# Double-buffered prefetch of the x tile in the attention pass, with the SP load order and the DVE task places moved to suit

A Trainium2 kernel in raw Bass, reviewed for correctness before it was run.

## The reference

~~~python
import numpy as np
import jax
import jax.numpy as jnp
def _softmax(x, axis=-1):
    return jax.nn.softmax(x, axis=axis)
def _gelu(x):
    return jax.nn.gelu(x, approximate=True)
def _silu(x):
    return jax.nn.silu(x)
def _sigmoid(x):
    return jax.nn.sigmoid(x)
def _layernorm(x, axis=-1, eps=1e-05):
    m = jnp.mean(x, axis=axis, keepdims=True)
    v = jnp.var(x, axis=axis, keepdims=True)
    return (x - m) / jnp.sqrt(v + eps)
def _scatter_add(tgt, idx, src, axis=0):
    return tgt.at[idx].add(src)
def _segment_sum(src, seg, n):
    return jax.ops.segment_sum(src, seg, n)
kernel_name = 'mk_seq_preln_d1_jaxref_r4_6d8ef3'
def setup_inputs(seed: int=0):
    np.random.seed(seed)
    _w = jnp.asarray
    def _L0_attn_setup():
        import jax, jax.numpy as jnp
        import numpy as np
        D_MODEL = 512
        N_QUERY = 4
        N_HEAD = 8
        D_HEAD = D_MODEL // (N_QUERY * N_HEAD)
        D_KV = D_HEAD * N_HEAD
        BATCH, SEQ = (2, 512)
        key = jax.random.key(seed)
        ks = jax.random.split(key, 5)
        w_scale = 1.0 / np.sqrt(D_MODEL).astype(np.float32)
        x = jax.random.normal(ks[0], (BATCH, SEQ, D_MODEL), jnp.float32)
        Wq = jax.random.normal(ks[1], (D_MODEL, D_MODEL), jnp.float32) * w_scale
        Wk = jax.random.normal(ks[2], (D_KV, D_MODEL), jnp.float32) * w_scale
        Wv = jax.random.normal(ks[3], (D_KV, D_MODEL), jnp.float32) * w_scale
        memory = jax.random.normal(ks[4], (D_KV, D_KV), jnp.float32) * 0.02
        memory_norm = jnp.ones((D_KV, 1), jnp.float32)
        memory_weight = jnp.ones((1,), jnp.float32)
        return dict(x=x, Wq=Wq, Wk=Wk, Wv=Wv, memory=memory, memory_norm=memory_norm, memory_weight=memory_weight)
    _L0_attn_in = _L0_attn_setup()
    def _L0_ffn_setup():
        import jax, jax.numpy as jnp
        import numpy as np
        TOP_K = 4
        ROUTED_SCALE = 1.0
        NORM_TOPK = True
        B, S, H = (1, 512, 512)
        E, I = (16, 192)
        IS = 192
        key = jax.random.key(seed)
        ks = jax.random.split(key, 8)
        s = 0.02
        return {'hidden_states': jax.random.normal(ks[0], (B, S, H), jnp.float32), 'router_w': jax.random.normal(ks[1], (E, H), jnp.float32) * s, 'e_bias': jax.random.normal(ks[2], (E,), jnp.float32) * s, 'gate_up_proj': jax.random.normal(ks[3], (E, 2 * I, H), jnp.float32) * s, 'down_proj': jax.random.normal(ks[4], (E, H, I), jnp.float32) * s, 'shared_gate_w': jax.random.normal(ks[5], (IS, H), jnp.float32) * s, 'shared_up_w': jax.random.normal(ks[6], (IS, H), jnp.float32) * s, 'shared_down_w': jax.random.normal(ks[7], (H, IS), jnp.float32) * s}
    _L0_ffn_in = _L0_ffn_setup()
    _d = {'L0_attn_x': _L0_attn_in['x'], 'L0_attn_Wq': _L0_attn_in['Wq'], 'L0_attn_Wk': _L0_attn_in['Wk'], 'L0_attn_Wv': _L0_attn_in['Wv'], 'L0_attn_memory': _L0_attn_in['memory'], 'L0_attn_memory_norm': _L0_attn_in['memory_norm'], 'L0_attn_memory_weight': _L0_attn_in['memory_weight'], 'L0_ffn_router_w': _L0_ffn_in['router_w'], 'L0_ffn_e_bias': _L0_ffn_in['e_bias'], 'L0_ffn_gate_up_proj': _L0_ffn_in['gate_up_proj'], 'L0_ffn_down_proj': _L0_ffn_in['down_proj'], 'L0_ffn_shared_gate_w': _L0_ffn_in['shared_gate_w'], 'L0_ffn_shared_up_w': _L0_ffn_in['shared_up_w'], 'L0_ffn_shared_down_w': _L0_ffn_in['shared_down_w']}
    _x0 = _d['L0_attn_x']
    _d['L0_attn_x'] = jax.random.normal(jax.random.fold_in(jax.random.key(seed), 1), (8, 512, 512), dtype=_x0.dtype)
    del _x0
    return _d
def reference(L0_attn_x, L0_attn_Wq, L0_attn_Wk, L0_attn_Wv, L0_attn_memory, L0_attn_memory_norm, L0_attn_memory_weight, L0_ffn_router_w, L0_ffn_e_bias, L0_ffn_gate_up_proj, L0_ffn_down_proj, L0_ffn_shared_gate_w, L0_ffn_shared_up_w, L0_ffn_shared_down_w):
    def _L0_attn_ref(x, Wq, Wk, Wv, memory, memory_norm, memory_weight):
        import jax, jax.numpy as jnp
        import numpy as np
        D_MODEL = 512
        N_QUERY = 4
        N_HEAD = 8
        D_HEAD = D_MODEL // (N_QUERY * N_HEAD)
        D_KV = D_HEAD * N_HEAD
        BATCH, SEQ = (2, 512)
        b, s, d = x.shape
        q = x @ Wq.T
        k = x @ Wk.T
        v = x @ Wv.T
        qh = q.reshape(b, s, N_QUERY, N_HEAD, D_HEAD)
        kh = k.reshape(b, s, N_HEAD, D_HEAD)
        vh = v.reshape(b, s, N_HEAD, D_HEAD)
        scale = np.float32(1.0 / np.sqrt(np.float32(D_HEAD)))
        scores = jnp.einsum('bsqhd,bthd->bqhst', qh, kh) * scale
        probs = jax.nn.softmax(scores, axis=-1)
        a_dot = jnp.einsum('bqhst,bthd->bsqhd', probs, vh)
        a_dot = a_dot.reshape(b, s, N_QUERY * N_HEAD, D_HEAD)
        sigma_q = jax.nn.elu(q.reshape(b, s, N_QUERY, D_KV))
        a_mem = sigma_q @ memory / (sigma_q @ memory_norm)
        a_mem = a_mem.reshape(b, s, N_QUERY * N_HEAD, D_HEAD)
        w = jax.nn.sigmoid(memory_weight)
        out = a_dot * (1.0 - w) + a_mem * w
        return out.reshape(b, s, D_MODEL)
    def _L0_ffn_ref(hidden_states, router_w, e_bias, gate_up_proj, down_proj, shared_gate_w, shared_up_w, shared_down_w):
        import jax, jax.numpy as jnp
        import numpy as np
        TOP_K = 4
        ROUTED_SCALE = 1.0
        NORM_TOPK = True
        B, S, H = (1, 512, 512)
        E, I = (16, 192)
        IS = 192
        orig_shape = hidden_states.shape
        x = hidden_states.reshape(-1, orig_shape[-1])
        T = x.shape[0]
        scores = jax.nn.sigmoid(x @ router_w.T)
        _, topk_idx = jax.lax.top_k(scores + e_bias[None, :], TOP_K)
        topk_w = jnp.take_along_axis(scores, topk_idx, axis=1)
        if NORM_TOPK:
            topk_w = topk_w / (topk_w.sum(axis=-1, keepdims=True) + 1e-20)
        topk_w = topk_w * ROUTED_SCALE
        combine = jnp.zeros((T, E), x.dtype).at[jnp.arange(T)[:, None], topk_idx].add(topk_w)
        def step(acc, xs):
            gu_w, d_w, c = xs
            gu = x @ gu_w.T
            g, u = jnp.split(gu, 2, axis=1)
            y = jax.nn.silu(g) * u @ d_w.T
            return (acc + c[:, None] * y, None)
        routed, _ = jax.lax.scan(step, jnp.zeros_like(x), (gate_up_proj, down_proj, combine.T))
        shared = jax.nn.silu(x @ shared_gate_w.T) * (x @ shared_up_w.T) @ shared_down_w.T
        return (routed + shared).reshape(orig_shape)
    x = L0_attn_x
    x = x + _L0_attn_ref(_layernorm(x, axis=-1), L0_attn_Wq, L0_attn_Wk, L0_attn_Wv, L0_attn_memory, L0_attn_memory_norm, L0_attn_memory_weight)
    x = x + _L0_ffn_ref(_layernorm(x, axis=-1), L0_ffn_router_w, L0_ffn_e_bias, L0_ffn_gate_up_proj, L0_ffn_down_proj, L0_ffn_shared_gate_w, L0_ffn_shared_up_w, L0_ffn_shared_down_w)
    return x
_drawn_inputs = setup_inputs
def setup_inputs(seed=0):
    import zlib
    import numpy as np
    out = dict(_drawn_inputs(seed))
    spreads = {'L0_attn_memory_norm': (1.0, 0.2)}
    factors = {'L0_ffn_router_w': 4.583,
     'L0_ffn_e_bias': 8.0,
     'L0_ffn_gate_up_proj': 3.954,
     'L0_ffn_down_proj': 3.957,
     'L0_ffn_shared_gate_w': 3.002,
     'L0_ffn_shared_up_w': 2.937,
     'L0_ffn_shared_down_w': 2.939}
    for name, (base, spread) in spreads.items():
        noise = np.random.default_rng([zlib.crc32(name.encode()), seed]).standard_normal(out[name].shape)
        drawn = base * np.exp(spread * noise) if base else spread * noise
        out[name] = jnp.asarray(drawn.astype(out[name].dtype))
    for name, factor in factors.items():
        out[name] = (out[name] * factor).astype(out[name].dtype)
    return out
~~~

## The kernel before

This version passed the check below.

Parts that the change does not touch are left out, as marked.

~~~python
from contextlib import ExitStack
import numpy as np
import concourse.bass as bass
from concourse import mybir
ALU = mybir.AluOpType
ACT = mybir.ActivationFunctionType
F32 = mybir.dt.float32
BF16 = mybir.dt.bfloat16
U32 = mybir.dt.uint32
I32 = mybir.dt.int32
AX_X = mybir.AxisListType.X
P = 128
D = 512
DC = D // P
SEQ = 512
NQ = 4
NH = 8
DH = 16
UT = 256
EPS = 1e-5
E = 16
K = 4
I = 192
IR = I - P
PARTS = 3
ROWS = 6 * DH
MROWS = 2
SCALE = 1.0 / float(np.sqrt(np.float32(DH)))
def sizes(T):
    stride = T + P
    return stride, E * stride
def attention(nc, T, io, shared, keep, scratch):
    x, wq, wk, wv, memory, memory_norm, memory_weight, router_w, e_bias = io
    NU = T // UT
    ctx = ExitStack()
    def sb(name, shape, dt=F32):
        return ctx.enter_context(nc.sbuf_tensor(name, shape, dt))
    def sem(name):
        return ctx.enter_context(nc.semaphore(name))
    w_sb = sb("w_sb", [P, DC, D + 2 * P])
    mem_sb = sb("mem_sb", [P, P])
    memn_sb = sb("memn_sb", [P, 1])
    rw_sb = sb("rw_sb", [P, DC, E])
    eb_sb = sb("eb_sb", [P, E])
    identb = sb("identb", [P, P], BF16)
    before = sb("before", [P, P], BF16)
    ones = sb("ones", [P, P], BF16)
    gate = sb("gate", [P, 4])
    half = sb("half", [P, 2])
    x_sb = sb("x_sb", [P, 2, D])
    xn = sb("xn", [P, 2, D])
    xnT = sb("xnT", [P, DC, UT])
    stats = sb("stats", [P, 2, 6])
    mv = sb("mv", [P, 2, 2])
    rs = sb("rs", [P, 4, 2])
    qf = sb("qf", [P, NQ + 1, UT])
    rest = sb("rest", [P, NQ + 1, UT])
    parts = sb("parts", [P, NQ + 1, PARTS, UT], BF16)
    sg = sb("sg", [P, NQ, UT])
    sig = sb("sig", [P, NQ, UT])
    rn = sb("rn", [P, 2, 2, NQ])
    am = sb("am", [P, 2, D])
    v_all = sb("v_all", [P, T // P, P])
    qs = sb("qs", [P, 4, NQ, SEQ], BF16)
    ks = sb("ks", [P, 4, SEQ], BF16)
# ... lines 66 to 73 left out
    xm_sb = sb("xm_sb", [P, 2, D])
    x2 = sb("x2", [P, 2, D])
    xn2 = sb("xn2", [P, 2, D])
    xn2T = sb("xn2T", [P, DC, UT])
    stats2 = sb("stats2", [P, 2, 6])
    mv2 = sb("mv2", [P, 2, 2])
    rs2 = sb("rs2", [P, 4, 2])
    rt = sb("rt", [P, 3, 2, E])
    top8 = sb("top8", [P, 2, 8])
# ... lines 83 to 91 left out
    ps_max = ctx.enter_context(nc.psum_tensor("ps_max", [P, 2, 2, SEQ], F32))
    ps_exp = ctx.enter_context(nc.psum_tensor("ps_exp", [P, 2, SEQ], F32))
    ps_pv = ctx.enter_context(nc.psum_tensor("ps_pv", [P, SEQ], F32))
    ps_misc = ctx.enter_context(nc.psum_tensor("ps_misc", [P, SEQ], F32))
    misc_b = ps_misc[:, :].bitcast(BF16)
    identf, iota16, iotap, ebase, cnt, w_all, slot_all, e_all = (
        keep[k] for k in ("identf", "iota16", "iotap", "ebase", "cnt", "w_all", "slot_all", "e_all"))
    QK, XM, X2, XN2, XS = (scratch[k] for k in ("QK", "XM", "X2", "XN2", "XS"))
    STRIDE, ZERO_ROW = sizes(T)
# ... lines 101 to 106 left out
    s_gate = sem("s_gate")
    s_x = sem("s_x_loaded")
    s_bn = sem("s_bn")
    s_mv = sem("s_mean_var")
    s_rst = sem("s_rstd_steps")
    s_rstd = sem("s_rstd")
    s_xn = sem("s_xn")
    s_xnTp = sem("s_xnT_in_psum")
    s_xnT = sem("s_xnT")
# ... lines 116 to 148 left out
    s_x2st = sem("s_x2_xn2_stored")
    s_bn2 = sem("s_bn2")
    s_mv2 = sem("s_mean_var2")
    s_rst2 = sem("s_rstd2_steps")
    s_rstd2 = sem("s_rstd2")
    s_xn2 = sem("s_xn2")
    s_xn2Tp = sem("s_xn2T_in_psum")
    s_xn2T = sem("s_xn2T")
    s_lg = sem("s_logits")
    s_el = sem("s_exp_logits")
    s_rt = sem("s_router_steps")
    s_mkb = sem("s_chosen")
    s_rkp = sem("s_rank_in_psum")
    s_rt2 = sem("s_slot_steps")
    s_slot = sem("s_slots")
    s_sct = sem("s_scattered")
    s_spg = sem("s_sp_gate")
    s_plg = sem("s_pool_gate")
    s_dvg = sem("s_dve_gate")
    QK_DMAS = NH * 16
    STAGED = 9 * 16
    ROUTER = 13
    SLOTS = 6
    NB = NU
    PHASES = [(0, None, None, 1), (1, None, None, 1), (2, 0, None, 1), (3, 1, None, 2), (5, 3, 0, 1), (6, 4, 1, NU - 6),
              (None, NB - 2, NU - 5, 1), (None, NB - 1, NU - 4, 1), (None, NB, NU - 3, 1), (None, None, NU - 2, 2)]
    def phases(eng, body):
        for a0, b0, c0, repeats in PHASES:
            if repeats == 1:
                body(a0, b0, c0)
            else:
                with eng.Fori(0, repeats) as r:
                    body(*(None if i is None else r + i for i in (a0, b0, c0)))
    def heads_of(b):
        return [(k, 4 * b + k) for k in range(4)]
    MID, END = 0.0, 0.5
    def schedule(a, c, of_a, of_c):
        def at(place):
            for of, unit in ((of_a, a), (of_c, c)):
                for task in of.get(place, []) if unit is not None else []:
                    task()
        return at
    def alone(at):
        for e in range(16):
            at(e + MID)
            at(e + END)
    def runs(g, lo, hi):
        return lo <= g < hi if isinstance(g, int) else True
    NG = 4 * NB
    block = ctx.enter_context(nc.Block())
    @block.sync
    def _(sp):
        def wait(s, n):
            sp.wait_ge(s, n)
            sp.sem_inc(s_spg, 1)
        sp.dma_start(identf[:], scratch["c_identf"]).then_inc(s_const, 16)
        sp.dma_start(iota16[:], scratch["c_iota16"]).then_inc(s_const, 16)
        sp.dma_start(iotap[:], scratch["c_iotap"]).then_inc(s_const, 16)
        sp.dma_start(rest[:, 0, 0:P], scratch["c_before"]).then_inc(s_const, 16)
        sp.dma_start(gate[:, 0:1], memory_weight.partition_broadcast(P)).then_inc(s_const, 16)
        def store_xm(a):
            wait(s_am, 2 * a + 2)
            sp.dma_start(XM[bass.ds(a, 1)].rearrange("o t p d -> (o p) t d"), am[:]).then_inc(s_xmst, 16)
        def load_x(a):
            if not (isinstance(a, int) and a == 0):
                store_xm(a - 1)
            rows = x.rearrange("(u t p) d -> p u t d", p=P, t=2)
            sp.dma_start(x_sb[:], rows[:, bass.ds(a, 1), :, :]).then_inc(s_x, 16)
        def stage_head(b, k, g):
            if not (isinstance(g, int) and g < 4):
                wait(s_sc, 16 * g - 48)
            if k == 0:
                wait(s_qk, QK_DMAS * 2 * (b // 2) + 2 * QK_DMAS)
            src = QK[bass.ds(b, 1), k]
            q = src[:, 0:NQ].rearrange("o q r t -> (o r) q t")
            kk = src[:, NQ].rearrange("o r t -> (o r) t")
            for to, n in ((0, 3), (3, 2), (5, 1)):
                sp.dma_start(qs[to * DH:(to + n) * DH, k], q[0:n * DH]).then_inc(s_stage[k], 16)
            for to, part in enumerate((0, 0, 0, 1, 1, 2)):
                sp.dma_start(ks[to * DH:(to + 1) * DH, k], kk[part * DH:(part + 1) * DH]).then_inc(s_stage[k], 16)
        def max_rows(g, k):
            wait(s_mT, g + 1)
            for part in range(MROWS):
                sp.dma_start(qs[ROWS + part:ROWS + part + 1, k].rearrange("p q (s j) -> p (q s) j", j=P),
                             mT[16 * part:16 * part + 16, k % 2]).then_inc(s_mrow[k], 16)
        def loads(a, b, c):
            if a is not None:
                load_x(a)
            elif isinstance(b, int) and b == NB - 2:
                store_xm(NU - 1)
            if c is not None:
                if not (isinstance(c, int) and c == 0):
                    wait(s_x2, 2 * c)
                wait(s_xmst, 16 * c + 16)
                sp.dma_start(xm_sb[:], XM[bass.ds(c, 1)].rearrange("o t p d -> (o p) t d")).then_inc(s_xml, 16)
        def body(a, b, c):
            if b is not None:
                for k, g in heads_of(b):
                    if k == 1:
                        loads(a, b, c)
                    if runs(g, 0, NG):
                        stage_head(b, k, g)
                    if runs(g, 2, NG + 2):
                        max_rows(g - 2, (k + 2) % 4)
            else:
                loads(a, b, c)
            if c is not None:
                wait(s_x2, 2 * c + 2)
                sp.dma_start(X2[bass.ds(c, 1)].rearrange("o t p d -> (o p) t d"), x2[:]).then_inc(s_x2st, 16)
                wait(s_xn2, 2 * c + 2)
                sp.dma_start(XN2[bass.ds(c, 1)].rearrange("o t p d -> (o p) t d"), xn2[:]).then_inc(s_x2st, 16)
        sp.dma_start(w_sb[:, :, 0:D], wq).then_inc(s_w, 16)
        sp.dma_start(w_sb[:, :, D:D + P], wk).then_inc(s_w, 16)
        sp.dma_start(w_sb[:, :, D + P:], wv).then_inc(s_w, 16)
        sp.dma_start(mem_sb[:], memory).then_inc(s_w, 16)
        sp.dma_start(memn_sb[:], memory_norm).then_inc(s_w, 16)
        sp.dma_start(rw_sb[:], router_w).then_inc(s_eb, 16)
        sp.dma_start(eb_sb[:], e_bias.partition_broadcast(P)).then_inc(s_eb, 16)
        sp.dma_start(ebase[:], scratch["c_ebase"]).then_inc(s_eb, 16)
        for k in ("sgu", "sdn", "sdnr"):
            sp.dma_start(keep[k][:], shared[k]).then_inc(s_ws, 16)
        phases(sp, body)
        sp.wait_ge(s_ws, 48)
        sp.wait_ge(s_x2st, 32 * NU)
    @block.gpsimd
    def _(pool):
        def wait(s, n):
            pool.wait_ge(s, n)
            pool.sem_inc(s_plg, 1)
        def copy(out, in_):
            return pool.tensor_scalar(out, in_, 1.0, 0.0, ALU.mult, ALU.add)
        pool.memset(half[:], -0.5).then_inc(s_cstp, 1)
        pool.memset(vs[:], 0.0).then_inc(s_cstp, 1)
        pool.wait_ge(s_cstp, 2)
        pool.memset(vs[:, :, :, DH:DH + 1], 1.0).then_inc(s_cstp, 1)
        pool.wait_ge(s_cstp, 3)
        def rstd(u, mv_, rs_, ready, steps, done):
            wait(ready, 2 * u + 2)
            var = mv_[:, :, 1]
            pool.tensor_scalar(rs_[:, 0, :], var, 1.0, EPS, ALU.mult, ALU.add).then_inc(steps, 1)
            wait(steps, 5 * u + 1)
            pool.tensor_tensor(rs_[:, 1, :], rs_[:, 0, :], half[:], ALU.pow).then_inc(steps, 1)
            wait(steps, 5 * u + 2)
            pool.tensor_tensor(rs_[:, 2, :], rs_[:, 0, :], rs_[:, 1, :], ALU.mult).then_inc(steps, 1)
            wait(steps, 5 * u + 3)
            pool.tensor_tensor(rs_[:, 2, :], rs_[:, 2, :], rs_[:, 1, :], ALU.mult).then_inc(steps, 1)
            wait(steps, 5 * u + 4)
            pool.tensor_scalar(rs_[:, 2, :], rs_[:, 2, :], -0.5, 1.5, ALU.mult, ALU.add).then_inc(steps, 1)
            wait(steps, 5 * u + 5)
            pool.tensor_tensor(rs_[:, 3, :], rs_[:, 1, :], rs_[:, 2, :], ALU.mult).then_inc(done, 1)
        def split(a):
            wait(s_qf, 3 * a + 3)
# ... lines 301 to 303 left out
            wait(s_split, 3 * a + 1)
            pool.tensor_tensor(rest[:], qf[:], parts[:, :, 0], ALU.subtract).then_inc(s_split, 1)
            wait(s_split, 3 * a + 2)
            copy(parts[:, :, 1], rest[:]).then_inc(s_split, 1)
            wait(s_split, 3 * a + 3)
            pool.tensor_tensor(parts[:, :, 2], rest[:], parts[:, :, 1], ALU.subtract).then_inc(s_parts, 1)
        def store_split(a):
            wait(s_parts, a + 1)
            for h in range(NH):
                dst = QK[bass.ds(2 * (a // 2) + h // 4, 1), h % 4].rearrange("o q (s d) t -> (o d) (q s) t", d=DH)
                pool.dma_start(dst[:, :, bass.ds((a % 2) * UT, UT)],
                               parts[h * DH:(h + 1) * DH].rearrange("p q s t -> p (q s) t")).then_inc(s_qk, 16)
        def stage_v(b, k, g):
            if not (isinstance(g, int) and g < 4):
                wait(s_pv, 4 * g - 12)
            if k == 0:
                wait(s_v, 2 * (b // 2) + 2)
            src = v_all[:, bass.ds((b // 2) * 4, 4), bass.ds((b % 2) * 4 * DH + k * DH, DH)]
            pool.tensor_copy(vs[:, k, :, 0:DH], src).then_inc(s_vs, 1)
        def scatter(c):
            wait(s_slot, c + 1)
            wait(s_xn2, 2 * c + 2)
            for t in range(2):
                for j in range(K):
                    at = slot_now[:, t, j:j + 1]
                    pool.indirect_dma_start(XS, bass.IndirectOffsetOnAxis(ap=at, axis=0), xn2[:, t], None).then_inc(s_sct, 16)
        def body(a, b, c):
            def head_v(k):
                if b is not None and runs(4 * b + k, 0, NG):
                    stage_v(b, k, 4 * b + k)
            head_v(0)
            head_v(1)
            if a is not None:
                rstd(a, mv, rs, s_mv, s_rst, s_rstd)
            if c is not None:
                rstd(c, mv2, rs2, s_mv2, s_rst2, s_rstd2)
            head_v(2)
            if a is not None:
                split(a)
            head_v(3)
            if a is not None:
                store_split(a)
            if c is not None:
                scatter(c)
        phases(pool, body)
        pool.wait_ge(s_sct, NU * 2 * K * 16)
    @block.scalar
    def _(act):
        act.wait_ge(s_const, 16 * 5)
        act.activation(gate[:, 1:2], gate[:, 0:1], ACT.Exp, scale=-1.0).then_inc(s_gate, 1)
        def body(a, b, c):
            def xnT_out(t):
                act.wait_ge(s_xnTp, 2 * a + t + 1)
                act.activation(xnT[:, :, t * P:(t + 1) * P], ps_misc[:, :].rearrange("p (c t) -> p c t", c=DC),
                               ACT.Copy).then_inc(s_xnT, 1)
            def q_out(j):
                act.wait_ge(s_proj, 3 * a + j + 1)
                if j == 0 and not (isinstance(a, int) and a == 0):
                    act.wait_ge(s_parts, a)
                    act.wait_ge(s_sig, a)
                act.activation(qf[:, 2 * j:2 * j + 2], ps_misc[:, :].rearrange("p (q t) -> p q t", q=2),
                               ACT.Copy).then_inc(s_qf, 1)
            def kv_out():
                act.wait_ge(s_proj, 3 * a + 3)
                act.activation(v_all[:, bass.ds(2 * a, 2)], ps_misc[:, UT:].rearrange("p (t f) -> p t f", t=2),
                               ACT.Copy).then_inc(s_v, 1)
                act.activation(qf[:, NQ], ps_misc[:, 0:UT], ACT.Copy).then_inc(s_qf, 1)
            def exp_q():
                act.wait_ge(s_qf, 3 * a + 3)
                act.activation(sg[:], qf[:, 0:NQ], ACT.Exp).then_inc(s_eq, 1)
            def xn2T_out(t):
                act.wait_ge(s_xn2Tp, 2 * c + t + 1)
                act.activation(xn2T[:, :, t * P:(t + 1) * P], ps_misc[:, :].rearrange("p (c t) -> p c t", c=DC),
                               ACT.Copy).then_inc(s_xn2T, 1)
            def exp_logits():
                act.wait_ge(s_lg, c + 1)
                act.activation(rt[:, 0], ps_misc[:, 0:2 * E].rearrange("p (t e) -> p t e", t=2), ACT.Exp,
                               scale=-1.0).then_inc(s_el, 1)
            at = schedule(a, c, {5: [lambda: xnT_out(0)], 6: [lambda: xnT_out(1)], 7: [lambda: q_out(0)],
                                 8: [lambda: q_out(1)], 9: [kv_out, exp_q]},
                          {7 + END: [lambda: xn2T_out(0)], 8 + END: [lambda: xn2T_out(1)], 10: [exp_logits]})
            def exps(g, s, qs_):
                for q in qs_:
# ... lines 387 to 396 left out
            def mT_out(g, k):
# ... lines 398 to 401 left out
                act.activation(mT[:, (k + 1) % 2], misc_b[0:32, 0:P], ACT.Copy).then_inc(s_mT, 1)
            if b is None:
                alone(at)
                return
            for k, g in heads_of(b):
                for s in range(4):
                    if runs(g, 2, NG + 2):
                        exps(g, s, (0, 1))
                    at(4 * k + s + MID)
                    if runs(g, 2, NG + 2):
                        exps(g, s, (2, 3))
                    at(4 * k + s + END)
                    if s == 0 and runs(g, 3, NG + 3):
                        oT_out(g)
# ... lines 416 to 419 left out
    def _(dve):
# ... lines 421 to 426 left out
        dve.reciprocal(gate[:, 1:2], gate[:, 2:3]).then_inc(s_gate, 1)
        dve.wait_ge(s_gate, 3)
        dve.tensor_scalar(gate[:, 3:4], gate[:, 1:2], -1.0, 1.0, ALU.mult, ALU.add).then_inc(s_gate, 1)
        dve.wait_ge(s_gate, 4)
        dve.wait_ge(s_cst, 3)
        dve.wait_ge(s_eb, 48)
        dve.wait_ge(s_const, 16 * 5)
        dve.tensor_copy(identb[:], identf[:]).then_inc(s_cst, 1)
        dve.tensor_copy(before[:], rest[:, 0, 0:P]).then_inc(s_cst, 1)
        dve.sem_inc(s_misc, 1)
        def gated(s, n):
            dve.wait_ge(s, n)
            dve.sem_inc(s_dvg, 1)
        def body(a, b, c):
            def stats_of(u, t, src, st, mv_, bn, done):
                dve.bn_stats(st[:, t], src[:, t]).then_inc(bn, 1)
                gated(bn, 2 * u + t + 1)
                dve.bn_aggr(mv_[:, t], st[:, t]).then_inc(done, 1)
            def normalise(u, t, src, out, mv_, rs_, ready, done):
                dve.wait_ge(ready, u + 1)
                dve.tensor_scalar(out[:, t], src[:, t], mv_[:, t, 0:1], rs_[:, 3, t:t + 1], ALU.subtract,
                                  ALU.mult).then_inc(done, 1)
            def a_stats(t):
                gated(s_x, 16 * a + 16)
                stats_of(a, t, x_sb, stats, mv, s_bn, s_mv)
            def a_norm(t):
                if not (isinstance(a, int) and a == 0):
                    dve.wait_ge(s_xnTp, 2 * a)
                normalise(a, t, x_sb, xn, mv, rs, s_rstd, s_xn)
            def a_elu(step):
                if step == 0:
                    dve.wait_ge(s_eq, a + 1)
                    dve.tensor_scalar(sg[:], sg[:], 1.0, -1.0, ALU.min, ALU.add).then_inc(s_eq1, 1)
                else:
                    dve.wait_ge(s_eq1, a + 1)
                    dve.tensor_tensor(sig[:], qf[:, 0:NQ], sg[:], ALU.max).then_inc(s_sig, 1)
            def mem_norm():
                dve.wait_ge(s_den, a + 1)
                dve.reciprocal(rn[:, 0], ps_misc[:, 0:2 * NQ].rearrange("p (t q) -> p t q", t=2)).then_inc(s_rn, 1)
                dve.wait_ge(s_rn, 2 * a + 1)
                dve.tensor_scalar(rn[:, 1], rn[:, 0], gate[:, 1:2], None, ALU.mult).then_inc(s_rn, 1)
            def mem_out(t):
                dve.wait_ge(s_rn, 2 * a + 2)
                dve.wait_ge(s_amp, 2 * a + t + 1)
                if t == 0 and not (isinstance(a, int) and a == 0):
                    dve.wait_ge(s_xmst, 16 * a)
                for q in range(NQ):
                    f = slice(q * P, (q + 1) * P)
                    last = dve.scalar_tensor_tensor(am[:, t, f], ps_misc[:, f], rn[:, 1, t, q:q + 1], x_sb[:, t, f],
                                                    ALU.mult, ALU.add)
                last.then_inc(s_am, 1)
            def c_residual(t):
                dve.wait_ge(s_xml, 16 * c + 16)
                dve.wait_ge(s_o, 8 * (c // 2) + 8)
                if not (isinstance(c, int) and c == 0):
                    dve.wait_ge(s_x2st, 32 * c)
                for hf in range(2):
                    ring = (2 * (c // 2) + hf) % 8
                    o = o_all[:, bass.ds(ring, 1), bass.ds((2 * (c % 2) + t) * NQ, NQ)].rearrange("p r q h d -> p (r q) (h d)")
                    x4 = x2[:, t].rearrange("p (q v f) -> p q v f", q=NQ, v=2)[:, :, hf]
                    m4 = xm_sb[:, t].rearrange("p (q v f) -> p q v f", q=NQ, v=2)[:, :, hf]
                    last = dve.scalar_tensor_tensor(x4, o, gate[:, 3:4], m4, ALU.mult, ALU.add)
                last.then_inc(s_x2, 1)
            def c_stats(t):
                gated(s_x2, 2 * c + t + 1)
                stats_of(c, t, x2, stats2, mv2, s_bn2, s_mv2)
            def c_norm(t):
                if not (isinstance(c, int) and c == 0):
                    dve.wait_ge(s_sct, 2 * K * 16 * c)
                    dve.wait_ge(s_xn2Tp, 2 * c)
                normalise(c, t, x2, xn2, mv2, rs2, s_rstd2, s_xn2)
            def link(ins, n):
                ins.then_inc(s_rt, 1)
                gated(s_rt, ROUTER * c + n)
            def router():
                dve.wait_ge(s_el, c + 1)
                link(dve.tensor_scalar(rt[:, 2], rt[:, 0], 1.0, None, ALU.add), 1)
                link(dve.reciprocal(rt[:, 1], rt[:, 2]), 2)
                link(dve.tensor_tensor(rt[:, 2], rt[:, 1], eb_sb[:, :].unsqueeze(1).to_broadcast([P, 2, E]), ALU.add), 3)
            def best():
                for t in range(2):
                    link(dve.max(top8[:, t], rt[:, 2, t]), 4 + t)
                for t in range(2):
                    link(dve.max_index(idx8[:, t], top8[:, t], rt[:, 2, t]), 6 + t)
            def chosen():
                link(dve.tensor_copy(idxf[:], idx8[:, :, 0:K]), 8)
# ... lines 513 to 524 left out
            def ranks_of():
                link2(dve.reciprocal(wk4[:, 2, :, 0:1], wk4[:, 1, :, 1:2]), 1)
                link2(dve.tensor_tensor(w_all[:, bass.ds(2 * c, 2)], wk4[:, 0], wk4[:, 2, :, 0:1].to_broadcast([P, 2, K]),
                                       ALU.mult), 2)
                dve.wait_ge(s_rkp, c + 1)
                ranks = ps_misc[:, 0:3 * E].rearrange("p (t e) -> p t e", e=E)
                link2(dve.tensor_tensor(rk[:, 0], ranks[:, 0:2], cnt[:, 0].unsqueeze(1).to_broadcast([P, 2, E]), ALU.add), 3)
                dve.tensor_tensor(cnt[:, 0], ranks[:, 2], cnt[:, 0], ALU.add).then_inc(s_misc, 1)
            def slots():
                link2(dve.tensor_tensor(rk[:, 1], rk[:, 0], ebase[:, :].unsqueeze(1).to_broadcast([P, 2, E]), ALU.add), 4)
                link2(dve.tensor_tensor(mw[:], mk[:], rk[:, 1].unsqueeze(2).to_broadcast([P, 2, K, E]), ALU.mult), 5)
                link2(dve.tensor_reduce(slotf[:], mw[:], AX_X, ALU.add), 6)
                if not (isinstance(c, int) and c == 0):
                    dve.wait_ge(s_sct, 2 * K * 16 * c)
                dve.tensor_copy(slot_all[:, bass.ds(2 * c, 2)], slotf[:])
                dve.tensor_copy(e_all[:, bass.ds(2 * c, 2)], idxf[:])
                dve.tensor_copy(slot_now[:], slotf[:]).then_inc(s_slot, 1)
            at = schedule(a, c, {1: [lambda: a_stats(0)], 1 + END: [lambda: a_stats(1)], 4: [lambda: a_norm(0)],
                                 4 + END: [lambda: a_norm(1)], 9 + END: [lambda: a_elu(0)], 10: [lambda: a_elu(1)],
                                 11: [mem_norm], 12: [lambda: mem_out(0)], 15: [lambda: mem_out(1)]},
                          {0: [lambda: c_residual(0)], 0 + END: [lambda: c_residual(1)], 2: [lambda: c_stats(0)],
                           2 + END: [lambda: c_stats(1)], 5: [lambda: c_norm(0)], 5 + END: [lambda: c_norm(1)],
                           10 + END: [router], 11: [best], 11 + END: [chosen], 12 + END: [weights], 13: [ranks_of],
                           13 + END: [slots]})
            def split_max(g, k):
                dve.wait_ge(s_maxd, 8 * g)
                j = (k + 1) % 2
                if not (isinstance(g, int) and g < 3):
                    dve.wait_ge(s_mTp, g - 2)
                dve.tensor_scalar(mb[:, j, 0], mx[:, j], -1.0, None, ALU.mult).then_inc(s_mh, 1)
                dve.wait_ge(s_mh, g)
                dve.scalar_tensor_tensor(mb[:, j, 1], mx[:, j], -1.0, mb[:, j, 0], ALU.mult, ALU.subtract).then_inc(s_mb, 1)
            def maxima(g, k, s, p):
                dve.wait_ge(s_maxp, 8 * g + 2 * s + p + 1)
                dve.tensor_reduce(mx[:, k % 2, 4 * s + 2 * p:4 * s + 2 * p + 2], ps_max[:, p], AX_X,
                                  ALU.max).then_inc(s_maxd, 1)
            def o_out(g, k):
                v = ps_misc[:, :].rearrange("p (n e) -> p n e", e=32)
                dve.wait_ge(s_otp, g - 2)
                dve.reciprocal(rec[:, :].unsqueeze(2), v[:, :, DH:DH + 1]).then_inc(s_rec, 1)
                dve.wait_ge(s_rec, g - 2)
                kk = (k + 1) % 4
                bb = b if k == 3 else b - 1
                dve.tensor_tensor(o_all[:, bass.ds(bb % 8, 1), :, kk].rearrange("p r n d -> p (r n) d"), v[:, :, 0:DH],
                                  rec[:, :].unsqueeze(2).to_broadcast([P, 16, DH]), ALU.mult).then_inc(s_o, 1)
            if b is None:
                alone(at)
                return
            for k, g in heads_of(b):
                for s in range(4):
                    if s == 0 and runs(g, 1, NG + 1):
                        split_max(g, k)
                    if runs(g, 0, NG):
                        maxima(g, k, s, 0)
                    at(4 * k + s + MID)
                    if runs(g, 0, NG):
                        maxima(g, k, s, 1)
                    at(4 * k + s + END)
                    if s == 2 and runs(g, 3, NG + 3):
                        o_out(g, k)
        phases(dve, body)
    @block.tensor
    def _(pe):
# ... lines 588 to 591 left out
        def body(a, b, c):
# ... lines 593 to 595 left out
            def set_free(s, n):
                last_use[:] = [(s, n)]
            def transposes(src, t, ready, n, done):
                pe.wait_ge(ready, n)
                for i in range(DC):
                    mm = pe.transpose(ps_misc[:, i * P:(i + 1) * P], src[:, t, i * P:(i + 1) * P], identf[:])
                mm.then_inc(done, 1)
            def a_T(t):
                free_misc()
                transposes(xn, t, s_xn, 2 * a + t + 1, s_xnTp)
                set_free(s_xnT, 2 * a + t + 1)
            def a_q(j):
                free_misc()
                pe.wait_ge(s_xnT, 2 * a + 2)
                for q in range(2):
                    o = (2 * j + q) * P
                    for i in range(DC):
                        mm = pe.matmul(ps_misc[:, q * UT:(q + 1) * UT], w_sb[:, i, o:o + P], xnT[:, i], start=(i == 0),
                                       stop=(i == DC - 1))
                mm.then_inc(s_proj, 1)
                set_free(s_qf, 3 * a + j + 1)
            def a_kv():
                free_misc()
                for i in range(DC):
                    pe.matmul(ps_misc[:, 0:UT], w_sb[:, i, D:D + P], xnT[:, i], start=(i == 0), stop=(i == DC - 1))
                for t in range(2):
                    for i in range(DC):
                        mm = pe.matmul(ps_misc[:, UT + t * P:UT + (t + 1) * P], xnT[:, i, t * P:(t + 1) * P],
                                       w_sb[:, i, D + P:D + 2 * P], start=(i == 0), stop=(i == DC - 1))
                mm.then_inc(s_proj, 1)
                set_free(s_qf, 3 * a + 3)
            def a_den():
                free_misc()
                pe.wait_ge(s_sig, a + 1)
                for t in range(2):
                    for q in range(NQ):
                        mm = pe.matmul(ps_misc[:, t * NQ + q:t * NQ + q + 1], sig[:, q, t * P:(t + 1) * P], memn_sb[:],
                                       start=True, stop=True)
                mm.then_inc(s_den, 1)
                set_free(s_rn, 2 * a + 1)
            def a_mem(t):
                free_misc()
                for q in range(NQ):
                    mm = pe.matmul(ps_misc[:, q * P:(q + 1) * P], sig[:, q, t * P:(t + 1) * P], mem_sb[:], start=True,
                                   stop=True)
                mm.then_inc(s_amp, 1)
                set_free(s_am, 2 * a + t + 1)
            def c_T(t):
                free_misc()
                transposes(xn2, t, s_xn2, 2 * c + t + 1, s_xn2Tp)
                set_free(s_xn2T, 2 * c + t + 1)
            def c_logits():
                free_misc()
                pe.wait_ge(s_xn2T, 2 * c + 2)
                for t in range(2):
                    for i in range(DC):
                        mm = pe.matmul(ps_misc[:, t * E:(t + 1) * E], xn2T[:, i, t * P:(t + 1) * P], rw_sb[:, i],
                                       start=(i == 0), stop=(i == DC - 1))
                mm.then_inc(s_lg, 1)
                set_free(s_el, c + 1)
            def c_rank():
                free_misc()
                pe.wait_ge(s_mkb, c + 1)
                for to, terms in enumerate((((before, 0),), ((before, 1), (ones, 0)), ((ones, 0), (ones, 1)))):
                    for n, (m, t) in enumerate(terms):
                        mm = pe.matmul(ps_misc[:, to * E:(to + 1) * E], m[:], mkb[:, t], start=(n == 0),
                                       stop=(n == len(terms) - 1))
                mm.then_inc(s_rkp, 1)
# ... lines 664 to 739 left out
def feed_forward(nc, T, io, keep, scratch, out):
    wts_w, dnr_w = io
    NT = T // P
    NR = NT * K + E
    NS0 = 4
    R0, R1 = NS0, NS0 + NR
    NTILES = NT + NR
    LATE = 2
    NREST = NT - (NTILES - R1 - LATE)
    RING = 4
    W = DC * 2 * I + D
    SUMS = 2 * K
    STRIDE, ZERO_ROW = sizes(T)
    ctx = ExitStack()
    def sb(name, shape, dt=F32):
        return ctx.enter_context(nc.sbuf_tensor(name, shape, dt))
    def sem(name):
        return ctx.enter_context(nc.semaphore(name))
# ... lines 758 to 788 left out
    ps_x = ctx.enter_context(nc.psum_tensor("ps_x", [P, 2, DC, P], F32))
    ps_gu = ctx.enter_context(nc.psum_tensor("ps_gu", [P, 2, D], F32))
    ps_h = ctx.enter_context(nc.psum_tensor("ps_h", [P, 2, DC, P], F32))
    ps_y = ctx.enter_context(nc.psum_tensor("ps_y", [P, 2, D], F32))
# ... lines 793 to 819 left out
    SHARED, ROUTED = 0, 1
# ... lines 821 to 831 left out
    RUNS = [(h, SHARED, False, 1, 1) for h in range(H0)] + \
# ... lines 833 to 858 left out
    def _(sp):
        def wait(s, n):
            sp.wait_ge(s, n)
            sp.sem_inc(s_spg, 1)
        def load_x(tile):
            after(wait, s_xp, tile.n - 1)
            if tile.kind == SHARED:
                sp.dma_start(xt[:, tile.p], rows_of(XN2, tile.t)).then_inc(s_x[tile.p], 16)
            else:
                row = sp.value_load(tab[0:1, 0, bass.ds(tile.j, 1)], min_val=0, max_val=ZERO_ROW)
                sp.dma_start(xt[:, tile.p], XS[bass.ds(row, P)]).then_inc(s_x[tile.p], 16)
        def load_x2(tile):
            after(wait, s_y, tile.n - 1)
            sp.dma_start(x2t[:, tile.p], rows_of(X2, tile.t)).then_inc(s_x2[tile.p], 16)
        def store_out(n):
            wait(s_sum, SUMS * n + SUMS)
            sp.dma_start(rows_of(out, n), acc[:, bass.ds(n, 1)].rearrange("p o d -> p (o d)")).then_inc(s_out, 16)
        first = [Tile(0, p).of(SHARED, False, p) for p in range(2)]
        load_x(first[0])
# ... lines 878 to 899 left out
    def _(pool):
# ... lines 901 to 903 left out
        def load_weights(e, i):
            pool.dma_start(wts_sb[:, bass.ds(e, 1)], wts_w[:, bass.ds(e, 1)]).then_inc(s_wr[i], 16)
            if i == 0:
                pool.dma_start(dnr_sb[:, bass.ds(e // 2, 1)], dnr_w[:, bass.ds(e // 2, 1)]).then_inc(s_wr[i], 16)
        def weights_ready(h, i):
            wait(s_wr[i], (32 if i == 0 else 16) * (h + 1))
# ... lines 910 to 962 left out
    def _(dve):
# ... lines 964 to 1021 left out
        def hidden(tile):
# ... lines 1023 to 1031 left out
            else:
                last = dve.tensor_tensor(h[:, 0:I], up, gs[:, tile.p], ALU.mult)
            last.then_inc(s_h, 1)
        def y_sum(tile):
            dve.wait_ge(s_yp, tile.n + 1)
# ... lines 1037 to 1043 left out
        def want(n, ring):
            dve.tensor_copy(at_now[:, ring], at_all[:, bass.ds(K * n, K)]).then_inc(s_at, 1)
        def combine(n, ring, more):
            if isinstance(n, int) and n < NS0:
# ... lines 1048 to 1091 left out
    def _(pe):
        def transpose_x(tile):
            pe.wait_ge(s_x[tile.p], 16 * tile.h + 16)
            after(pe.wait_ge, s_xT, tile.n - 1)
            for i in range(DC):
# ... lines 1097 to 1151 left out
INPUTS = ["wq", "wk", "wv", "memory", "memory_norm", "memory_weight", "router_w", "e_bias"]
def build(nc, T, a, out):
    stride, zero_row = sizes(T)
    NU, NT = T // UT, T // P
    def dram(name, shape, dt=F32):
        return nc.dram_tensor(name, shape, dt).ap()
# ... lines 1158 to 1174 left out
def constants(T):
# ... lines 1176 to 1180 left out
    return {
        "c_identf": np.eye(P, dtype=np.float32),
        "c_before": (i[:, None] < i[None, :]).astype(np.float32),
        "c_iota16": np.tile(np.arange(E, dtype=np.float32), (P, 1)),
        "c_iotap": i[:, None].astype(np.float32),
        "c_ebase": np.tile(np.arange(E, dtype=np.float32) * stride, (P, 1)),
        "c_jrow": np.tile(jrow.astype(np.float32), (P, 1, 1)),
    }
def kept(nc, ctx, T):
    def sb(name, shape, dt=F32):
        return ctx.enter_context(nc.sbuf_tensor(name, shape, dt))
# ... lines 1192 to 1195 left out
def kernel(L0_attn_x, L0_attn_Wq, L0_attn_Wk, L0_attn_Wv, L0_attn_memory, L0_attn_memory_norm, L0_attn_memory_weight,
# ... lines 1197 to 1199 left out
    from concourse.bass_utils import run_bass_kernel_spmd
    def chunks(w, rows=P):
        w = np.asarray(w)
        return np.ascontiguousarray(w.reshape(w.shape[0] // rows, rows, -1).transpose(1, 0, 2))
    x = np.asarray(L0_attn_x)
    B, S, _ = x.shape
    T = B * S
# ... lines 1207 to 1228 left out
    a = {k: nc.dram_tensor(f"in_{k}", v.shape, mybir.dt.from_np(v.dtype), kind="ExternalInput").ap() for k, v in arrays.items()}
    out = nc.dram_tensor("out", [B, S, D], F32, kind="ExternalOutput").ap()
# ... lines 1231 to 1234 left out
~~~

## The change

The x tile gets a second slot, so that the load for unit a+1 is issued during unit a instead of at the start of the unit that needs it. `load_x(0)` goes out ahead of the weight loads, and each later load follows the store of the unit whose slot it takes over. The statistics of x move to the first place of the trip, since their data should already be there. The residual of the second half moves back one place to give its own load time. The last trip with an attention unit is peeled off the steady loop so that no load runs past the end of x.

~~~diff
--- before.py
+++ after.py
@@ -46,9 +46,9 @@
     before = sb("before", [P, P], BF16)
     ones = sb("ones", [P, P], BF16)
     gate = sb("gate", [P, 4])
     half = sb("half", [P, 2])
-    x_sb = sb("x_sb", [P, 2, D])
+    x_sb = sb("x_sb", [P, 2, 2, D])
     xn = sb("xn", [P, 2, D])
     xnT = sb("xnT", [P, DC, UT])
     stats = sb("stats", [P, 2, 6])
     mv = sb("mv", [P, 2, 2])
@@ -169,9 +169,9 @@
     STAGED = 9 * 16
     ROUTER = 13
     SLOTS = 6
     NB = NU
-    PHASES = [(0, None, None, 1), (1, None, None, 1), (2, 0, None, 1), (3, 1, None, 2), (5, 3, 0, 1), (6, 4, 1, NU - 6),
+    PHASES = [(0, None, None, 1), (1, None, None, 1), (2, 0, None, 1), (3, 1, None, 2), (5, 3, 0, 1), (6, 4, 1, NU - 7), (NU - 1, NB - 3, NU - 6, 1),
               (None, NB - 2, NU - 5, 1), (None, NB - 1, NU - 4, 1), (None, NB, NU - 3, 1), (None, None, NU - 2, 2)]
     def phases(eng, body):
         for a0, b0, c0, repeats in PHASES:
             if repeats == 1:
@@ -209,12 +209,10 @@
         def store_xm(a):
             wait(s_am, 2 * a + 2)
             sp.dma_start(XM[bass.ds(a, 1)].rearrange("o t p d -> (o p) t d"), am[:]).then_inc(s_xmst, 16)
         def load_x(a):
-            if not (isinstance(a, int) and a == 0):
-                store_xm(a - 1)
             rows = x.rearrange("(u t p) d -> p u t d", p=P, t=2)
-            sp.dma_start(x_sb[:], rows[:, bass.ds(a, 1), :, :]).then_inc(s_x, 16)
+            sp.dma_start(x_sb[:, bass.ds(a % 2, 1)], rows[:, bass.ds(a, 1), :, :]).then_inc(s_x, 16)
         def stage_head(b, k, g):
             if not (isinstance(g, int) and g < 4):
                 wait(s_sc, 16 * g - 48)
             if k == 0:
@@ -231,17 +229,20 @@
             for part in range(MROWS):
                 sp.dma_start(qs[ROWS + part:ROWS + part + 1, k].rearrange("p q (s j) -> p (q s) j", j=P),
                              mT[16 * part:16 * part + 16, k % 2]).then_inc(s_mrow[k], 16)
         def loads(a, b, c):
-            if a is not None:
-                load_x(a)
-            elif isinstance(b, int) and b == NB - 2:
-                store_xm(NU - 1)
             if c is not None:
                 if not (isinstance(c, int) and c == 0):
                     wait(s_x2, 2 * c)
                 wait(s_xmst, 16 * c + 16)
                 sp.dma_start(xm_sb[:], XM[bass.ds(c, 1)].rearrange("o t p d -> (o p) t d")).then_inc(s_xml, 16)
+            if a is not None:
+                if not (isinstance(a, int) and a == 0):
+                    store_xm(a - 1)
+                if not (isinstance(a, int) and a == NU - 1):
+                    load_x(a + 1)
+            elif isinstance(b, int) and b == NB - 2:
+                store_xm(NU - 1)
         def body(a, b, c):
             if b is not None:
                 for k, g in heads_of(b):
                     if k == 1:
@@ -256,8 +257,9 @@
                 wait(s_x2, 2 * c + 2)
                 sp.dma_start(X2[bass.ds(c, 1)].rearrange("o t p d -> (o p) t d"), x2[:]).then_inc(s_x2st, 16)
                 wait(s_xn2, 2 * c + 2)
                 sp.dma_start(XN2[bass.ds(c, 1)].rearrange("o t p d -> (o p) t d"), xn2[:]).then_inc(s_x2st, 16)
+        load_x(0)
         sp.dma_start(w_sb[:, :, 0:D], wq).then_inc(s_w, 16)
         sp.dma_start(w_sb[:, :, D:D + P], wk).then_inc(s_w, 16)
         sp.dma_start(w_sb[:, :, D + P:], wv).then_inc(s_w, 16)
         sp.dma_start(mem_sb[:], memory).then_inc(s_w, 16)
@@ -438,22 +440,24 @@
             dve.wait_ge(s, n)
             dve.sem_inc(s_dvg, 1)
         def body(a, b, c):
             def stats_of(u, t, src, st, mv_, bn, done):
-                dve.bn_stats(st[:, t], src[:, t]).then_inc(bn, 1)
+                dve.bn_stats(st[:, t], src).then_inc(bn, 1)
                 gated(bn, 2 * u + t + 1)
                 dve.bn_aggr(mv_[:, t], st[:, t]).then_inc(done, 1)
             def normalise(u, t, src, out, mv_, rs_, ready, done):
                 dve.wait_ge(ready, u + 1)
-                dve.tensor_scalar(out[:, t], src[:, t], mv_[:, t, 0:1], rs_[:, 3, t:t + 1], ALU.subtract,
+                dve.tensor_scalar(out[:, t], src, mv_[:, t, 0:1], rs_[:, 3, t:t + 1], ALU.subtract,
                                   ALU.mult).then_inc(done, 1)
+            def x_of(t):
+                return x_sb[:, bass.ds(a % 2, 1), t].rearrange("p o d -> p (o d)")
             def a_stats(t):
                 gated(s_x, 16 * a + 16)
-                stats_of(a, t, x_sb, stats, mv, s_bn, s_mv)
+                stats_of(a, t, x_of(t), stats, mv, s_bn, s_mv)
             def a_norm(t):
                 if not (isinstance(a, int) and a == 0):
                     dve.wait_ge(s_xnTp, 2 * a)
-                normalise(a, t, x_sb, xn, mv, rs, s_rstd, s_xn)
+                normalise(a, t, x_of(t), xn, mv, rs, s_rstd, s_xn)
             def a_elu(step):
                 if step == 0:
                     dve.wait_ge(s_eq, a + 1)
                     dve.tensor_scalar(sg[:], sg[:], 1.0, -1.0, ALU.min, ALU.add).then_inc(s_eq1, 1)
@@ -471,9 +475,9 @@
                 if t == 0 and not (isinstance(a, int) and a == 0):
                     dve.wait_ge(s_xmst, 16 * a)
                 for q in range(NQ):
                     f = slice(q * P, (q + 1) * P)
-                    last = dve.scalar_tensor_tensor(am[:, t, f], ps_misc[:, f], rn[:, 1, t, q:q + 1], x_sb[:, t, f],
+                    last = dve.scalar_tensor_tensor(am[:, t, f], ps_misc[:, f], rn[:, 1, t, q:q + 1], x_of(t)[:, f],
                                                     ALU.mult, ALU.add)
                 last.then_inc(s_am, 1)
             def c_residual(t):
                 dve.wait_ge(s_xml, 16 * c + 16)
@@ -488,14 +492,14 @@
                     last = dve.scalar_tensor_tensor(x4, o, gate[:, 3:4], m4, ALU.mult, ALU.add)
                 last.then_inc(s_x2, 1)
             def c_stats(t):
                 gated(s_x2, 2 * c + t + 1)
-                stats_of(c, t, x2, stats2, mv2, s_bn2, s_mv2)
+                stats_of(c, t, x2[:, t], stats2, mv2, s_bn2, s_mv2)
             def c_norm(t):
                 if not (isinstance(c, int) and c == 0):
                     dve.wait_ge(s_sct, 2 * K * 16 * c)
                     dve.wait_ge(s_xn2Tp, 2 * c)
-                normalise(c, t, x2, xn2, mv2, rs2, s_rstd2, s_xn2)
+                normalise(c, t, x2[:, t], xn2, mv2, rs2, s_rstd2, s_xn2)
             def link(ins, n):
                 ins.then_inc(s_rt, 1)
                 gated(s_rt, ROUTER * c + n)
             def router():
@@ -538,13 +542,13 @@
                     dve.wait_ge(s_sct, 2 * K * 16 * c)
                 dve.tensor_copy(slot_all[:, bass.ds(2 * c, 2)], slotf[:])
                 dve.tensor_copy(e_all[:, bass.ds(2 * c, 2)], idxf[:])
                 dve.tensor_copy(slot_now[:], slotf[:]).then_inc(s_slot, 1)
-            at = schedule(a, c, {1: [lambda: a_stats(0)], 1 + END: [lambda: a_stats(1)], 4: [lambda: a_norm(0)],
+            at = schedule(a, c, {0: [lambda: a_stats(0)], 0 + END: [lambda: a_stats(1)], 4: [lambda: a_norm(0)],
                                  4 + END: [lambda: a_norm(1)], 9 + END: [lambda: a_elu(0)], 10: [lambda: a_elu(1)],
                                  11: [mem_norm], 12: [lambda: mem_out(0)], 15: [lambda: mem_out(1)]},
-                          {0: [lambda: c_residual(0)], 0 + END: [lambda: c_residual(1)], 2: [lambda: c_stats(0)],
-                           2 + END: [lambda: c_stats(1)], 5: [lambda: c_norm(0)], 5 + END: [lambda: c_norm(1)],
+                          {1: [lambda: c_residual(0)], 1 + END: [lambda: c_residual(1)], 3: [lambda: c_stats(0)],
+                           3 + END: [lambda: c_stats(1)], 5: [lambda: c_norm(0)], 5 + END: [lambda: c_norm(1)],
                            10 + END: [router], 11: [best], 11 + END: [chosen], 12 + END: [weights], 13: [ranks_of],
                            13 + END: [slots]})
             def split_max(g, k):
                 dve.wait_ge(s_maxd, 8 * g)
~~~

## The check

The check is the build for the chip, then a run in the instruction-level simulator with its race detector on. The run must end, and the outputs must be finite and agree with the reference within bounds. The ways it can end:

A. it passes
B. a data race: two accesses to the same memory (SBUF, PSUM or DRAM) that nothing orders, a PSUM bank conflict among them
C. a semaphore race: a wait that different increments can meet, or an increment or clear that is not ordered with a wait and can change what the wait sees
D. deadlock or hang: instructions wait on each other for ever, whether the build finds the cycle, the simulator stops, or the run times out
E. NaN or inf turns up in an output or on the way
F. wrong values: finite, but they differ from the reference by more than the check allows
G. a read of memory that was never written or still holds another tile's data, or an access out of bounds
H. the build refuses the kernel: no space, an operand or instruction that the hardware rules do not allow, or a check of the builder such as low-precision accumulation
I. the chip stops the program with an error

## The review, before the run

With T = 4096, NU = NB = 16.

**Trips.** The steady phase `(6, 4, 1, NU - 7)` covers a = 6..14, b = 4..12, c = 1..9. The peeled phase is (15, 13, 10), and the tail starts at (None, 14, 11). Each unit appears once. The largest dynamic `load_x(a + 1)` is 15, and the integer a = 15 skips the load. `store_xm` runs for 0..14 under a = 1..15 and for 15 under b = 14. Safe.

**Slot reuse in x_sb.** `load_x(a + 1)` writes slot (a+1)%2, last used by unit a-1. Its readers are a_stats, a_norm and mem_out, all on DVE. `store_xm(a - 1)` first waits `s_am` ≥ 2a, the increment on the last instruction of mem_out(a-1, 1). The overwrite is ordered. At a = 0, slot 1 has no earlier reader.

**xm_sb, am, XM.** The XM load still waits `s_x2` ≥ 2c and `s_xmst` ≥ 16c+16, and store_xm(c) was issued about four trips earlier. mem_out(a) waits `s_xmst` ≥ 16a before rewriting `am`. Safe.

**Deadlock.** At place 0 DVE needs load_x(a), which SP issued one trip earlier. At place 1 it needs `s_xml`. SP reaches that load after stage_head(4b) and max_rows(4b-2), which depend only on earlier heads and on the `s_qk` stores of earlier units. The wait for `s_am` looks back to DVE's previous trip. c_stats at 3 still precedes c_norm at 5, and pool's rstd order is unchanged. The moved tasks do not touch ps_misc, so its order holds. No cycle found.

**Shapes.** `x_sb[:, bass.ds(a % 2, 1), t].rearrange("p o d -> p (o d)")` gives [P, D], as the old `src[:, t]` did. x2 is now passed as `x2[:, t]`. The DMA is [P,1,2,D] on both sides. Register expressions with `% 2` in `bass.ds` exist elsewhere. The new slot costs 4 KiB per partition. The visible tensors leave room, though some allocations are hidden. Numerics are unchanged.

**Semaphore s_x: least trusted.** Both slots count on one semaphore, through `.then_inc(s_x, 16)`. Before the change, load_x(a) followed a wait on mem_out(a-1), which lies after a_stats(a-1) had waited for load a-1, so only one load was ever in flight.

Now SP issues load_x(0), then the weight loads, and in body(0) load_x(1). Nothing on SP waits between them. DVE's `gated(s_x, 16 * a + 16)` asks for 16 at a = 0, while the two DMAs bring up to 32 increments. By the count alone, eight from each would satisfy it.

The same holds on later trips, at a = 1 and a = 2. There load_x(a+1) waits for `s_am` ≥ 2a, which proves that load a-1 landed (`s_x` ≥ 16a) and says nothing about load a. The wait for 16a+16 can therefore be met there by a mixture of loads a and a+1. On these trips c is None, so SP's end-of-body waits on `s_x2` and `s_xn2` are not issued.

Issue on the same queue does not help. The Trainium skill's page "DMA: Bandwidth & Descriptors" says a DMA's engines finish independently, completion is not FIFO per issuing engine, and each in-flight slot needs its own semaphore.

The rest of the kernel follows that rule: `s_stage[k]`, `s_mrow[k]`, and in feed_forward `s_x[tile.p]` and `s_x2[tile.p]`. On `s_const`, `s_eb` and `s_x2st`, which several DMAs share, the visible waits ask for the whole total. So the version that passed gives no evidence that the detector tolerates this pattern. The remedy is one semaphore per parity, or an SP wait for load a before load a+1 is issued.

If the detector treats DMAs of one queue as completing in order with whole increments, the kernel should pass. It might also name the unordered write and read of x_sb instead.

A 0.20, B 0.07, C 0.62, D 0.03, E 0.01, F 0.02, G 0.01, H 0.03, I 0.01

Forecast: C

## The result

The version failed with a semaphore race.

~~~text
SemaphoreRace: SP (I-73) increments semaphore 107:s_x_loaded from 32 to 48 and is not ordered after DVE (I-3839)'s wait for it >= 32, which can be met by SP (I-69) (incremented it to 32) and also by this update: on hardware the wait may pass after either.
~~~

## The repair

A later version passed the same check. Against the failing version:

~~~diff
--- before.py
+++ after.py
@@ -232,33 +232,38 @@
         def loads(a, b, c):
             if c is not None:
                 if not (isinstance(c, int) and c == 0):
                     wait(s_x2, 2 * c)
                 wait(s_xmst, 16 * c + 16)
                 sp.dma_start(xm_sb[:], XM[bass.ds(c, 1)].rearrange("o t p d -> (o p) t d")).then_inc(s_xml, 16)
             if a is not None:
                 if not (isinstance(a, int) and a == 0):
                     store_xm(a - 1)
-                if not (isinstance(a, int) and a == NU - 1):
-                    load_x(a + 1)
             elif isinstance(b, int) and b == NB - 2:
                 store_xm(NU - 1)
+        def next_x(a):
+            if a is not None and not (isinstance(a, int) and a == NU - 1):
+                wait(s_mv, 2 * a + 2)
+                load_x(a + 1)
         def body(a, b, c):
             if b is not None:
                 for k, g in heads_of(b):
+                    if k == 2:
+                        next_x(a)
                     if k == 1:
                         loads(a, b, c)
                     if runs(g, 0, NG):
                         stage_head(b, k, g)
                     if runs(g, 2, NG + 2):
                         max_rows(g - 2, (k + 2) % 4)
             else:
                 loads(a, b, c)
+                next_x(a)
             if c is not None:
                 wait(s_x2, 2 * c + 2)
                 sp.dma_start(X2[bass.ds(c, 1)].rearrange("o t p d -> (o p) t d"), x2[:]).then_inc(s_x2st, 16)
                 wait(s_xn2, 2 * c + 2)
                 sp.dma_start(XN2[bass.ds(c, 1)].rearrange("o t p d -> (o p) t d"), xn2[:]).then_inc(s_x2st, 16)
         load_x(0)
         sp.dma_start(w_sb[:, :, 0:D], wq).then_inc(s_w, 16)
         sp.dma_start(w_sb[:, :, D:D + P], wk).then_inc(s_w, 16)
         sp.dma_start(w_sb[:, :, D + P:], wv).then_inc(s_w, 16)
~~~

## Which parts matter

Each of these was run through the same check:

- only the part of the repair at lines 241 to 245 (from `if not (isinstance(a, int) and a == NU - 1):`) of the failing version: deadlocked ("DeadlockException: Deadlock detected! / simulate(): machine quiescent with 15 timeline(s) still parked — deadlock: /   core 0 I-1969: parked on SemWait { wait: SyncWait { sync_type: semaphore, id: 113, ant_name: Some("s_xnT_in_psum"), wait_mode: sem_ge_imm, wait_value: Some(3), wait_reg: None }, receive_overhead_ns: 8 }")
- the repair without its part at lines 248 to 248 (from `if k == 1:`) of the failing version: deadlocked ("DeadlockException: Deadlock detected! / simulate(): machine quiescent with 10 timeline(s) still parked — deadlock: /   core 0 I-1065: parked on SemWait { wait: SyncWait { sync_type: semaphore, id: 109, ant_name: Some("s_mean_var"), wait_mode: sem_ge_reg, wait_value: None, wait_reg: Some("Pool_tmp_1062") }, receive_overhead_ns: 8 }")
- the repair without its part at lines 256 to 256 (from `if c is not None:`) of the failing version: deadlocked ("DeadlockException: Deadlock detected! / simulate(): machine quiescent with 15 timeline(s) still parked — deadlock: /   core 0 I-2021: parked on SemWait { wait: SyncWait { sync_type: semaphore, id: 113, ant_name: Some("s_xnT_in_psum"), wait_mode: sem_ge_imm, wait_value: Some(3), wait_reg: None }, receive_overhead_ns: 8 }")

## Why

**The fault.** `load_x(a + 1)` in `loads` is issued with no proof that DVE has passed its wait for load a. All x loads count on one semaphore, through `.then_inc(s_x, 16)`.

Each load adds 16. The update from 16 to 32 (I-69) is therefore `load_x(1)`, issued in trip a = 0. The update from 32 to 48 (I-73) is `load_x(2)`, issued in trip a = 1. DVE's wait for >= 32 is `gated(s_x, 16 * a + 16)` at a = 1.

Before `load_x(2)`, SP waits only in `store_xm(0)`, for `s_am` >= 2. That value comes from `mem_out(1)` of unit 0, at place 15 of DVE's trip 0. DVE's wait for 32 stands at place 0 of trip 1, later in DVE's order. So `s_am` >= 2 shows that DVE passed its wait for 16 and says nothing about its wait for 32. SP can have loads 1 and 2 in flight together, and parts of both can bring `s_x` to 32 while x_sb slot 1 is incomplete. The message names this pair of updates and says that the wait may pass after either.

The old code was safe for the same reason seen from the other side. It issued `load_x(a)` after `s_am` >= 2a, when DVE had already passed its wait for load a-1. The prefetch moved the load one unit earlier and kept the same wait.

**The repair.** `wait(s_mv, 2 * a + 2)` in `next_x` is the cure. `s_mv` rises once per `bn_aggr`, twice per unit, and both come after DVE's `gated(s_x, 16 * a + 16)`. So load a+1 is issued only after DVE has passed the wait for load a. One load counts on `s_x` at a time, as before the change. This is a real ordering; it does not merely silence the check.

The other lines give the load a new place:

- With only the part at 241 to 245, `next_x` is defined and never called, so only `load_x(0)` is issued. The run parks on `s_xnT_in_psum` >= 3, which is ACT's `2 * a + t + 1` at a = 1, t = 0. That waits on PE's transposes, which need DVE's `xn` of unit 1, which needs load 1.
- Without the call in the `else` branch, the trips a = 0 and 1 issue no load. Load 1 is missing, and the parked wait is the same.
- Without the call at `k == 2`, loads 1 and 2 go out but load 3 does not. The first missing unit is a = 3, in the first repeated phase. The report shows a Pool wait on `s_mean_var` with a register value, which fits.

So the calls are needed because the old call was removed. They do not order anything by themselves.

**Not settled.** No run has the moved calls without the wait. By the code it would still race, since trip 1 would again rest on `s_am` alone (not run). Nor does a run have the wait at the old place, so whether `k == 2` is required or only lets `stage_head` for k = 1 go out first is open.

The code also leaves load 1 unordered against the wait for 16. The tool reported the next pair, and nothing printed says why.

## On a chip

It could do harm: the Trainium skill's page "DMA: Bandwidth & Descriptors" reports that when two DMAs in flight share a semaphore, early completions of the second can fill the count and the first tile is read partly stale, as seen on trn2. In this kernel that needs load a to be still in flight when load a+1 starts, which the code does not exclude; how often it would happen is not shown.

## The review in hindsight

The review was right. The deciding step was to ask what `store_xm`'s wait proves: at a = 1 and a = 2, `s_am` >= 2a shows that DVE passed its wait for load a-1 and "says nothing about load a". Put at a = 1, that is the reported pair.

Its first worked case was load 1 against the wait for 16. The tool named load 2 against the wait for 32, which the review covers only under "on later trips".

One of the remedies was looser than the diagnosis. "One semaphore per parity" does not fit the repeated phases as written, where a is `r + i` and the semaphore of a `then_inc` is chosen when the code is built; the loop would need a body for each parity, for example by unrolling it by two. "An SP wait for load a" on `s_x` would make the data safe. The repair waits on DVE's own progress, `s_mv`. Neither alternative was run.

## What to carry to other kernels

When a load is moved ahead to prefetch into a second slot, check the semaphore as well as the slot: a wait that frees the buffer can be one unit too old to show that the previous load was consumed. Count how many DMAs can be in flight on each semaphore. If there are two and a wait asks for less than both, check for one semaphore per slot, for a signal that the consumer raises behind its wait for the previous load and that the next load waits on, or for the issuer's own wait for the previous load. In each form the load must still be ordered after the readers of its slot, and with one semaphore per slot the next load on that semaphore must still come after something that proves the previous load on it landed, such as its issuer's or the consumer's wait for it. When a call is moved, check that every branch of the trip still issues it, because the runs that lacked one call site deadlocked.
